# A change to a kernel

A Trainium2 kernel in Tile for eight cores. Each change is traced through the code before it is run; then its result is given, and at the end why.

## The inputs

From the reference program:

~~~python
kernel_name = 'mk_flamingo_gated_d1_seqx_r8_c419df'
~~~

The reference program's inputs, by name, type and shape, before any split over the cores:

~~~text
x: bfloat16 [8, 256, 128]
ctx_1024: bfloat16 [8, 512, 128]
g_xattn: bfloat16 [1]
g_ffn: bfloat16 [1]
L0_xattn_ln_gamma: bfloat16 [128]
L0_xattn_ln_beta: bfloat16 [128]
L0_xattn_w_q: bfloat16 [128, 1024]
L0_xattn_w_kv: bfloat16 [128, 2048]
L0_xattn_w_out: bfloat16 [1024, 128]
L0_xattn_b_out: bfloat16 [128]
L0_xattn_gate: bfloat16 [1]
L0_ffn_gate_w: bfloat16 [128, 8]
L0_ffn_w1: bfloat16 [8, 128, 512]
L0_ffn_w2: bfloat16 [8, 512, 128]
~~~

## The kernel

This version passes the check below.

~~~python
import math
from concourse import bass, mybir
from concourse.libnrt import PhysicalAddress, get_dma_mask_from_physical, logical_to_physical_core_id
_AX = ("core_a", "core_b", "hbm")
F32 = mybir.dt.float32
BF = mybir.dt.bfloat16
I32 = mybir.dt.int32
ACT = mybir.ActivationFunctionType
ALU = mybir.AluOpType
ENG = mybir.EngineType
X = mybir.AxisListType.X
def input_shard_spec():
    return {"x": (_AX, None, None), "ctx_1024": (_AX, None, None)}
def kernel(tc, ins, outs):
    nc = tc.nc
    out = outs[0]
    V, S, G, T = nc.vector, nc.scalar, nc.gpsimd, nc.tensor
    NP = 8
    CAP = 160.0
    EPS = 1e-5
    with (
        tc.sbuf_pool(name="const", bufs=1) as cp,
        tc.sbuf_pool(name="work", bufs=3) as wp,
        tc.psum_pool(name="ps_s", bufs=2) as pss,
        tc.psum_pool(name="ps_j", bufs=3) as psj,
        tc.psum_pool(name="ps_o", bufs=1) as pso,
        tc.manual_schedule(engines={ENG.PE, ENG.Activation, ENG.DVE}),
    ):
        S.preload_act_table_set("natural_log_exp_and_others")
        x_sb = cp.tile([128, 2, 128], BF, name="x_sb")
        ctx_sb = cp.tile([128, 4, 128], BF, name="ctx_sb")
        wq = cp.tile([128, 1024], BF, name="wq")
        wk = cp.tile([128, 1024], BF, name="wk")
        wv = cp.tile([128, 1024], BF, name="wv")
        wo = cp.tile([128, 8, 128], BF, name="wo")
        w1 = cp.tile([128, 8, 512], BF, name="w1")
        w2 = cp.tile([128, 8, 4, 128], BF, name="w2")
        gw = cp.tile([128, 8], BF, name="gw")
        gb = cp.tile([128, 2], BF, name="gb")
        brow = cp.tile([1, 128], BF, name="brow")
        gts = cp.tile([128, 3], BF, name="gts")
        nc.sync.dma_start(out=x_sb[:], in_=ins["x"][0].rearrange("(p q) d -> p q d", q=2))
        nc.scalar.dma_start(out=ctx_sb[:], in_=ins["ctx_1024"][0].rearrange("(p k) d -> p k d", k=4))
        nc.sync.dma_start(out=wk[:], in_=ins["L0_xattn_w_kv"][:, 0:1024])
        nc.scalar.dma_start(out=gb[:, 0:1], in_=ins["L0_xattn_ln_gamma"][:].unsqueeze(1))
        nc.scalar.dma_start(out=gb[:, 1:2], in_=ins["L0_xattn_ln_beta"][:].unsqueeze(1))
        nc.sync.dma_start(out=wq[:], in_=ins["L0_xattn_w_q"][:, :])
        nc.sync.dma_start(out=wv[:], in_=ins["L0_xattn_w_kv"][:, 1024:2048])
        nc.sync.dma_start(out=wo[:], in_=ins["L0_xattn_w_out"].rearrange("(c p) d -> p c d", p=128))
        nc.sync.dma_start(out=w1[:], in_=ins["L0_ffn_w1"].rearrange("e d f -> d e f"))
        nc.sync.dma_start(out=w2[:], in_=ins["L0_ffn_w2"].rearrange("e (p c) d -> p e c d", c=4))
        ident = cp.tile([128, 128], BF, name="ident")
        tri_i = cp.tile([128, 128], BF, name="tri_i")
        tri_s = cp.tile([128, 128], BF, name="tri_s")
        ones = cp.tile([128, 128], BF, name="ones")
        warm = cp.tile([128, 512], BF, name="warm")
        wgt = cp.tile([128, 2, 8], F32, name="wgt")
        eps2 = cp.tile([128, 1], F32, name="eps2")
        eps16 = cp.tile([128, 1], F32, name="eps16")
        every = cp.tile([128, 8, 256], BF, name="every")
        allc = cp.tile([1, 8, 8], F32, name="allc")
        rmask = cp.tile([1, 8, 8], F32, name="rmask")
        vaug = cp.tile([128, 4, 16, 66], BF, name="vaug")
        V.memset(ones[:], 1.0)
        V.memset(warm[:], 0.0)
        V.memset(eps2[:], EPS * EPS)
        V.memset(eps16[:], EPS * 16384.0)
        V.memset(vaug[:, :, :, 64:65], 1.0)
        G.affine_select(out=ident[:], in_=ones[:], compare_op=ALU.is_equal, fill=0.0, base=0, pattern=[[-1, 128]], channel_multiplier=1)
        G.dma_start(out=gts[:, 0:1], in_=ins["g_xattn"][:].partition_broadcast(128))
        G.dma_start(out=gts[:, 1:2], in_=ins["L0_xattn_gate"][:].partition_broadcast(128))
        G.dma_start(out=gts[:, 2:3], in_=ins["g_ffn"][:].partition_broadcast(128))
        G.dma_start(out=brow[:], in_=ins["L0_xattn_b_out"][:].unsqueeze(0))
        G.dma_start(out=gw[:], in_=ins["L0_ffn_gate_w"][:, :])
        pid = nc.partition_id()
        tabd = nc.inline_tensor(_rank_table(), name="rank_table")
        G.dma_start(out=rmask[:], in_=tabd[bass.ds(pid, 1), :].rearrange("a (r e) -> a r e", e=8))
        G.affine_select(out=tri_i[:], in_=ones[:], compare_op=ALU.is_ge, fill=0.0, base=0, pattern=[[1, 128]], channel_multiplier=-1)
        G.affine_select(out=tri_s[:], in_=ones[:], compare_op=ALU.is_gt, fill=0.0, base=0, pattern=[[1, 128]], channel_multiplier=-1)
        G.iota(wgt[:], pattern=[[0, 2], [-1, 8]], base=8, channel_multiplier=0, allow_small_or_imprecise_dtypes=True)
        G.memset(allc[:], 0.0)
        G.memset(every[:], 0.0)
        wt_ps = psj.tile([128, 512], F32, name="wt_ps", tag="pj")
        for i in range(5):
            T.matmul(wt_ps[:], ones[:], warm[:], start=True, stop=True)
        ctxT = cp.tile([128, 512], BF, name="ctxT")
        tp = psj.tile([128, 4, 128], BF, name="tp", tag="pj")
        for k in range(4):
            T.transpose(tp[:, k, :], ctx_sb[:, k, :], ident[:])
        st = cp.tile([128, 2, 6], F32, name="st")
        mv = cp.tile([128, 2, 2], F32, name="mv")
        r1 = cp.tile([128, 2], F32, name="r1")
        xh = cp.tile([128, 2, 128], BF, name="xh")
        for q in range(2):
            V.bn_stats(st[:, q, :], x_sb[:, q, :])
        for q in range(2):
            V.bn_aggr(mv[:, q, :], st[:, q, :])
        S.activation(r1[:], mv[:, :, 1], ACT.Ln, bias=eps2[:], scale=1.0 + EPS)
        S.activation(r1[:], r1[:], ACT.Exp, scale=-0.5)
        gbf = cp.tile([128, 2], F32, name="gbf")
        V.tensor_copy(ctxT[:], tp[:].rearrange("p a b -> p (a b)"))
        for q in range(2):
            V.tensor_scalar(xh[:, q, :], x_sb[:, q, :], mv[:, q, 0:1], r1[:, q:q + 1], op0=ALU.subtract, op1=ALU.mult)
        V.tensor_copy(gbf[:], gb[:])
        xT = cp.tile([128, 256], BF, name="xT")
        qT = cp.tile([128, NP, 256], BF, name="qT")
        kT = cp.tile([128, NP, 512], BF, name="kT")
        def proj_k(p, ev=None):
            a = psj.tile([128, 512], F32, name="kq", tag="pj")
            T.matmul(a[:], wk[:, p * 128:(p + 1) * 128], ctxT[:], start=True, stop=True)
            (ev or V.tensor_copy)(kT[:, p, :], a[:])
        def proj_q(p, ev=None):
            b = psj.tile([128, 2, 256], F32, name="qq", tag="pj")
            for i in range(2):
                T.matmul(b[:, i], wq[:, (p + i) * 128:(p + i + 1) * 128], xT[:], start=True, stop=True)
            (ev or V.tensor_copy)(qT[:, p:p + 2, :], b[:])
        def proj_v(half, k, ev=None):
            a = psj.tile([128, 8, 64], F32, name="vv", tag="pj")
            T.matmul(a[:], ctxT[:, k * 128:(k + 1) * 128], wv[:, half * 512:half * 512 + 512], start=True, stop=True)
            (ev or V.tensor_copy)(vaug[:, k, half * 8:half * 8 + 8, 0:64], a[:])
        proj_k(0)
        tx = psj.tile([128, 2, 128], BF, name="tx", tag="pj")
        for q in range(2):
            T.transpose(tx[:, q, :], xh[:, q, :], ident[:])
        V.tensor_scalar(xT[:], tx[:].rearrange("p a b -> p (a b)"), gbf[:, 0:1], gbf[:, 1:2], op0=ALU.mult, op1=ALU.add)
        proj_q(0, S.copy)
        op = pso.tile([128, 2, 128], F32, name="op", tag="op")
        recall = cp.tile([128, NP, 2, 2, 1], F32, name="recall")
        pts, pvs, ats = {}, {}, {}
        def scores(p, kh):
            sc = pss.tile([128, 2, 2, 256], F32, name="sc", tag="sc")
            for i in range(2):
                kc = kh * 2 + i
                for h in range(2):
                    T.matmul(sc[:, h, i, :], kT[h * 64:h * 64 + 64, p, kc * 128:(kc + 1) * 128], qT[h * 64:h * 64 + 64, p, :], start=True, stop=True)
            pt = wp.tile([128, 2, 2, 256], BF, name="pt", tag="pt")
            S.activation(pt[:], sc[:], ACT.Exp, scale=0.125)
            pts[p, kh] = pt
        def pvmm(p, kh):
            if kh == 0:
                pvs[p] = psj.tile([128, 2, 2, 65], F32, name="pv", tag="pj")
            pv, pt = pvs[p], pts[p, kh]
            for i in range(2):
                kc = kh * 2 + i
                for h in range(2):
                    for q in range(2):
                        first = kh == 0 and i == 0 and h == 0 and q == 0
                        T.matmul(pv[:, q, h, :], pt[:, h, i, q * 128:(q + 1) * 128], vaug[:, kc, 2 * p + h, 0:65], start=first, stop=(kc == 3), skip_group_check=True)
            if kh == 1:
                V.reciprocal(recall[:, p], pv[:, :, :, 64:65])
                at = wp.tile([128, 2, 2, 64], BF, name="at", tag="at")
                V.tensor_tensor(at[:], pv[:, :, :, 0:64], recall[:, p].to_broadcast([128, 2, 2, 64]), op=ALU.mult)
                ats[p] = at
        def outp(p):
            at = ats[p]
            ta = psj.tile([128, 2, 128], BF, name="ta", tag="pj")
            for q in range(2):
                T.transpose(ta[:, q, :], at[:, q, :, :].rearrange("p h d -> p (h d)"), ident[:])
            aT = wp.tile([128, 2, 128], BF, name="aT", tag="aT")
            V.tensor_copy(aT[:], ta[:])
            ats[p] = aT
        def outmm(p):
            if p == 0:
                for q in range(2):
                    T.matmul(op[:, q, :], ones[0:1, :], brow[:], start=(q == 0), stop=False, skip_group_check=True)
            aT = ats[p]
            for q in range(2):
                T.matmul(op[:, q, :], aT[:, q, :], wo[:, p, :], start=False, stop=(p == NP - 1), skip_group_check=True)
        scores(0, 0)
        proj_k(1)
        scores(0, 1)
        proj_v(0, 0)
        proj_v(0, 1)
        extra = {
            (0, 0): [lambda: proj_v(0, 2), lambda: proj_v(0, 3), lambda: proj_k(2)],
            (0, 1): [lambda: proj_q(2)],
            (1, 0): [lambda: proj_k(3)],
            (1, 1): [lambda: proj_v(1, 0)],
            (2, 0): [lambda: proj_k(4)],
            (2, 1): [lambda: proj_q(4), lambda: proj_v(1, 1)],
            (3, 0): [lambda: proj_k(5)],
            (3, 1): [lambda: proj_v(1, 2), lambda: proj_v(1, 3)],
            (4, 0): [lambda: proj_k(6)],
            (4, 1): [lambda: proj_q(6)],
            (5, 0): [lambda: proj_k(7)],
        }
        for p in range(NP):
            pvmm(p, 0)
            if p + 1 < NP:
                scores(p + 1, 0)
            if p > 0:
                outp(p - 1)
            for f in extra.get((p, 0), []):
                f()
            pvmm(p, 1)
            if p + 1 < NP:
                scores(p + 1, 1)
            for f in extra.get((p, 1), []):
                f()
            if p == 3:
                tg = cp.tile([128, 3], F32, name="tg")
                S.activation(tg[:], gts[:], ACT.Exp, scale=2.0)
                V.tensor_scalar_add(tg[:], tg[:], 1.0)
                V.reciprocal(tg[:], tg[:])
                V.tensor_scalar(tg[:], tg[:], -2.0, 1.0, op0=ALU.mult, op1=ALU.add)
                gx = cp.tile([128, 1], F32, name="gx")
                V.tensor_mul(gx[:], tg[:, 0:1], tg[:, 1:2])
            if p > 0:
                outmm(p - 1)
        outp(NP - 1)
        outmm(NP - 1)
        g1 = cp.tile([128, NP * 4], F32, name="g1")
        g2 = cp.tile([128, NP * 4], F32, name="g2")
        good = cp.tile([128, 1], F32, name="good")
        goodb = cp.tile([128, 1], BF, name="goodb")
        ngood = cp.tile([1, 1], I32, name="ngood")
        rcf = recall[:].rearrange("p a b c d -> p (a b c d)")
        V.tensor_scalar(g1[:], rcf, 1e-30, None, op0=ALU.is_ge)
        V.scalar_tensor_tensor(g2[:], rcf, 1e30, g1[:], op0=ALU.is_le, op1=ALU.mult, accum_out=good[:])
        G.tensor_copy(goodb[:], good[:])
        gp = psj.tile([1, 1], F32, name="gp", tag="pj")
        T.matmul(gp[:], goodb[:], ones[:, 0:1], start=True, stop=True)
        S.copy(ngood[:], gp[:])
        x2 = cp.tile([128, 2, 128], F32, name="x2")
        sm = cp.tile([128, 2], F32, name="sm")
        xcb = cp.tile([128, 2, 128], BF, name="xcb")
        xcT = cp.tile([128, 2, 128], BF, name="xcT")
        def post(src):
            for q in range(2):
                V.scalar_tensor_tensor(x2[:, q, :], src[:, q, :], gx[:], x_sb[:, q, :], op0=ALU.mult, op1=ALU.add, accum_out=sm[:, q:q + 1])
            for q in range(2):
                V.tensor_scalar(xcb[:, q, :], x2[:, q, :], 128.0, sm[:, q:q + 1], op0=ALU.mult, op1=ALU.subtract)
            tn = psj.tile([128, 2, 128], BF, name="tn", tag="pj")
            for q in range(2):
                T.transpose(tn[:, q, :], xcb[:, q, :], ident[:])
            V.tensor_copy(xcT[:], tn[:])
        post(op)
        flag = nc.values_load(ngood[:], min_val=0, max_val=128 * NP * 4)
        with tc.If(flag < 128 * NP * 4):
            _exact_attention(tc, nc, cp, pss, psj, NP, qT, kT, vaug, wo, brow, ones, ident, post)
        st2 = cp.tile([128, 2, 6], F32, name="st2")
        mv2 = cp.tile([128, 2, 2], F32, name="mv2")
        r2 = cp.tile([128, 2], F32, name="r2")
        xcf = cp.tile([128, 2, 128], F32, name="xcf")
        xl = cp.tile([128, 2, 128], BF, name="xl")
        xlT = cp.tile([128, 2, 128], BF, name="xlT")
        hps, hbs, yps = {}, {}, {}
        def ffn1(e):
            h = pss.tile([128, 4, 256], F32, name="h", tag="sc")
            hb = wp.tile([128, 4, 256], BF, name="hb", tag="hb")
            for c in range(4):
                T.matmul(h[:, c, :], w1[:, e, c::4], xcT[:].rearrange("p a b -> p (a b)"), start=True, stop=True)
            S.activation(hb[:, 0:2], h[:, 0:2], ACT.Relu)
            V.tensor_scalar_max(hb[:, 2:4], h[:, 2:4], 0.0)
            hbs[e] = hb
        def ffn2(e):
            yp = psj.tile([128, 2, 128], F32, name="yp", tag="pj")
            hb = hbs[e]
            n = 0
            for c in range(4):
                for q in range(2):
                    T.matmul(yp[:, q, :], hb[:, c, q * 128:(q + 1) * 128], w2[:, e, c, :], start=(n == 0), stop=(c == 3), skip_group_check=True)
                    n += 1
            yps[e] = yp
        yacc = cp.tile([128, 2, 128], F32, name="yacc")
        ohf = cp.tile([128, 2, 8], F32, name="ohf")
        oh = cp.tile([128, 2, 8], BF, name="oh")
        def comb(e):
            yp = yps[e]
            for q in range(2):
                if e == 0:
                    V.tensor_scalar(yacc[:, q, :], yp[:, q, :], ohf[:, q, e:e + 1], None, op0=ALU.mult)
                else:
                    V.scalar_tensor_tensor(yacc[:, q, :], yp[:, q, :], ohf[:, q, e:e + 1], yacc[:, q, :], op0=ALU.mult, op1=ALU.add)
        for q in range(2):
            V.tensor_scalar(xcf[:, q, :], x2[:, q, :], 128.0, sm[:, q:q + 1], op0=ALU.mult, op1=ALU.subtract)
        V.tensor_tensor(xl[:], xcf[:], xcb[:], op=ALU.subtract)
        ffn1(0)
        tl = psj.tile([128, 2, 128], BF, name="tl", tag="pj")
        for q in range(2):
            T.transpose(tl[:, q, :], xl[:, q, :], ident[:])
        V.tensor_copy(xlT[:], tl[:])
        lg = psj.tile([128, 2, 8], F32, name="lg", tag="pj")
        ffn1(1)
        for q in range(2):
            T.matmul(lg[:, q, :], xcT[:, q, :], gw[:], start=(q == 0), stop=False, skip_group_check=True)
            T.matmul(lg[:, q, :], xlT[:, q, :], gw[:], start=False, stop=(q == 1), skip_group_check=True)
        mx = cp.tile([128, 2, 1], F32, name="mx")
        V.reduce_max(mx[:], lg[:], axis=X)
        ls = cp.tile([128, 2, 8], F32, name="ls")
        V.tensor_tensor(ls[:], lg[:], mx[:].to_broadcast([128, 2, 8]), op=ALU.subtract)
        eq = cp.tile([128, 2, 8], F32, name="eq")
        V.scalar_tensor_tensor(eq[:], ls[:], 0.0, wgt[:], op0=ALU.is_ge, op1=ALU.mult)
        m2 = cp.tile([128, 2, 1], F32, name="m2")
        V.reduce_max(m2[:], eq[:], axis=X)
        V.tensor_tensor(oh[:], wgt[:], m2[:].to_broadcast([128, 2, 8]), op=ALU.is_equal)
        V.tensor_copy(ohf[:], oh[:])
        cn = psj.tile([128, 8], F32, name="cn", tag="pj")
        ffn2(0)
        for q in range(2):
            T.matmul(cn[:], ones[:], oh[:, q, :], start=(q == 0), stop=(q == 1))
        cnt = cp.tile([1, 8], F32, name="cnt")
        V.tensor_copy(cnt[:], cn[0:1, :])
        with tc.collective(replica_groups=[list(range(8))], shared_outs=[allc[:]], sems=1) as cc:
            inc = cc.remote_dma_broadcast_einops(allc[:], cnt[:], remote_sem=cc.sems[0], repeat="R p c -> S p R c")
            cc.wait_inc(cc.sems[0], inc, acquire=[allc[:]])
        for q in range(2):
            V.bn_stats(st2[:, q, :], x2[:, q, :])
        for q in range(2):
            V.bn_aggr(mv2[:, q, :], st2[:, q, :])
        S.activation(r2[:], mv2[:, :, 1], ACT.Ln, bias=eps16[:], scale=16384.0)
        S.activation(r2[:], r2[:], ACT.Exp, scale=-0.5)
        pe = cp.tile([128, 2, 8], F32, name="pe")
        pr = cp.tile([128, 2], F32, name="pr")
        for q in range(2):
            S.activation(pe[:, q], ls[:, q], ACT.Exp, scale=r2[:, q:q + 1], accum_out=pr[:, q:q + 1])
        for e in range(2, 8):
            ffn1(e)
            comb(e - 2)
            ffn2(e - 1)
            if e == 3:
                V.reciprocal(pr[:], pr[:])
                V.tensor_mul(pr[:], pr[:], r2[:])
                V.tensor_scalar_mul(pr[:], pr[:], tg[:, 2:3])
            if e == 6:
                om = cp.tile([1, 8, 8], F32, name="om")
                V.tensor_mul(om[:], allc[:], rmask[:])
                off = cp.tile([1, 8], BF, name="off")
                offl = cp.tile([1, 8], BF, name="offl")
                offf = cp.tile([1, 8], F32, name="offf")
                V.reduce_sum(offf[:], om[:].rearrange("a r e -> a e r"), axis=X)
                V.tensor_copy(off[:], offf[:])
                V.tensor_sub(offl[:], offf[:], off[:])
        cu = psj.tile([128, 2, 8], F32, name="cu", tag="pj")
        for q in range(2):
            T.matmul(cu[:, q, :], ones[0:1, :], off[:], start=(q == 0), stop=False, skip_group_check=True)
            T.matmul(cu[:, q, :], ones[0:1, :], offl[:], start=False, stop=False, skip_group_check=True)
            T.matmul(cu[:, q, :], tri_i[:], oh[:, q, :], start=False, stop=False, skip_group_check=True)
            T.matmul(cu[:, q, :], tri_i[:] if q == 1 else tri_s[:], oh[:, 1 - q, :], start=False, stop=True, skip_group_check=True)
        ps_ = cp.tile([128, 2, 8], F32, name="ps_")
        pos = cp.tile([128, 2, 1], F32, name="pos")
        wt = cp.tile([128, 2], F32, name="wt")
        comb(6)
        V.tensor_mul(ps_[:], cu[:], ohf[:])
        V.reduce_sum(pos[:], ps_[:], axis=X)
        V.scalar_tensor_tensor(wt[:], pos[:, :, 0], CAP, pr[:], op0=ALU.is_le, op1=ALU.mult)
        ffn2(7)
        comb(7)
        y = cp.tile([128, 2, 128], BF, name="y")
        for q in range(2):
            V.scalar_tensor_tensor(y[:, q, :], yacc[:, q, :], wt[:, q:q + 1], x2[:, q, :], op0=ALU.mult, op1=ALU.add)
        yf = y[:].rearrange("p q d -> p (q d)")
        with tc.collective(replica_groups=[list(range(8))], shared_outs=[every[:]], sems=1) as cc:
            for arm in tc.SwitchCoreId([mybir.EngineType.Pool], n=128):
                r = arm.logical % 8
                dst = logical_to_physical_core_id(arm.logical - r)
                pa = PhysicalAddress.from_phys(dst)
                mask = get_dma_mask_from_physical(int(arm) % 128, dst)
                cc.remote_dma(every[:, r, :], yf, remote_sem=cc.sems[0], pid=pa.pnc, routing_id=pa.rid, dma_engine_mask=mask)
                if r == 0:
                    total = 0
                    for rr in range(8):
                        src = logical_to_physical_core_id(arm.logical + rr)
                        total += bin(get_dma_mask_from_physical(src, dst)).count("1")
                    cc.wait_inc(cc.sems[0], total, acquire=[every[:]])
        nc.sync.dma_start(out=out[:, :, :].rearrange("r (p q) d -> p r (q d)", q=2), in_=every[:])
def _exact_attention(tc, nc, cp, pss, psj, NP, qT, kT, vaug, wo, brow, ones, ident, post):
    V, S, T = nc.vector, nc.scalar, nc.tensor
    kp = cp.tile([128, 512], BF, name="f_kp")
    qp = cp.tile([128, 256], BF, name="f_qp")
    vp = cp.tile([128, 4, 2, 66], BF, name="f_vp")
    wop = cp.tile([128, 128], BF, name="f_wop")
    acc = cp.tile([128, 2, 128], F32, name="f_acc")
    at = cp.tile([128, 2, 2, 64], BF, name="f_at")
    aT = cp.tile([128, 2, 128], BF, name="f_aT")
    mx = cp.tile([128, 1], F32, name="f_mx")
    rl = cp.tile([128, 1], F32, name="f_rl")
    pf = cp.tile([128, 4, 128], BF, name="f_pf")
    pT = cp.tile([128, 4, 128], BF, name="f_pT")
    b = psj.tile([128, 2, 128], F32, name="f_b", tag="pj")
    for q in range(2):
        T.matmul(b[:, q, :], ones[0:1, :], brow[:], start=True, stop=True)
    V.tensor_copy(acc[:], b[:])
    with tc.For_i(0, NP) as i:
        V.tensor_copy(kp[:], kT[:, bass.ds(i, 1), :].rearrange("p a b -> p (a b)"))
        V.tensor_copy(qp[:], qT[:, bass.ds(i, 1), :].rearrange("p a b -> p (a b)"))
        V.tensor_copy(vp[:], vaug[:, :, bass.ds(i * 2, 2), :])
        V.tensor_copy(wop[:], wo[:, bass.ds(i, 1), :].rearrange("p a b -> p (a b)"))
        for q in range(2):
            for h in range(2):
                hs = slice(h * 64, h * 64 + 64)
                sc = pss.tile([128, 512], F32, name="f_sc", tag="sc")
                T.matmul(sc[:], qp[hs, q * 128:(q + 1) * 128], kp[hs, :], start=True, stop=True)
                V.reduce_max(mx[:], sc[:], axis=X)
                V.tensor_scalar_mul(mx[:], mx[:], -0.125)
                S.activation(pf[:].rearrange("p a b -> p (a b)"), sc[:], ACT.Exp, bias=mx[:], scale=0.125)
                tp = psj.tile([128, 4, 128], BF, name="f_tp", tag="pj")
                for k in range(4):
                    T.transpose(tp[:, k, :], pf[:, k, :], ident[:])
                V.tensor_copy(pT[:], tp[:])
                pv = psj.tile([128, 65], F32, name="f_pv", tag="pj")
                for k in range(4):
                    T.matmul(pv[:], pT[:, k, :], vp[:, k, h, 0:65], start=(k == 0), stop=(k == 3))
                V.reciprocal(rl[:], pv[:, 64:65])
                V.tensor_scalar(at[:, q, h, :], pv[:, 0:64], rl[:], None, op0=ALU.mult)
        ta = psj.tile([128, 2, 128], BF, name="f_ta", tag="pj")
        for q in range(2):
            T.transpose(ta[:, q, :], at[:, q, :, :].rearrange("p h d -> p (h d)"), ident[:])
        V.tensor_copy(aT[:], ta[:])
        o = psj.tile([128, 2, 128], F32, name="f_o", tag="pj")
        for q in range(2):
            T.matmul(o[:, q, :], aT[:, q, :], wop[:], start=True, stop=True)
        V.tensor_add(acc[:], acc[:], o[:])
    post(acc)
def _rank_table():
    import numpy as np
    t = np.zeros((8, 64), np.float32)
    for r in range(8):
        t[r, : r * 8] = 1.0
    return t
~~~

## The check

Each version is built for the chip and then run in the instruction-level simulator with its race detector on. The run must end, and the outputs must be finite and agree with the reference within bounds. A version can fail by a data race, a semaphore race, a deadlock, NaN or inf, wrong values, a read of memory that it has not written, or a refusal by the build. The simulator fills memory that was never written with NaN and refuses most reads of bytes that still belong to an earlier tile. Tile gives a tile its slot at its first write; tiles of one tag take their slots in the order in which the code first writes them, while other ready work may be reordered; a deadlock over slots is found when the kernel is built. The race detector takes semaphore waits and drains, with what follows from them, as order. Queue order serves between TensorE's matmuls and transposes, except in the row-tile case below; on another engine it does not order a compute instruction's write after an earlier compute instruction's read, whatever the distance. It also counts as data races, when nothing orders them, two engines on one PSUM bank and 32-partition quadrant, reads included; two matmuls from different row tiles of one tiling mode into one bank and quadrant; and two Pool instructions in which different Q7 cores both read or both write the same 16 partitions, the cores being counted from each operand's start partition. A wait on an engine's compute instruction covers its earlier compute instructions. Most reads of SBUF or PSUM bytes last written under another tensor's name are refused, padding included.

## Change 1, to the kernel above

~~~diff
--- before.py
+++ after.py
@@ -236,7 +236,7 @@
             V.tensor_copy(xcT[:], tn[:])
         post(op)
         flag = nc.values_load(ngood[:], min_val=0, max_val=128 * NP * 4)
-        with tc.If(flag < 128 * NP * 4):
+        with tc.If(flag >= 128 * NP * 4):
             _exact_attention(tc, nc, cp, pss, psj, NP, qT, kT, vaug, wo, brow, ones, ident, post)
         st2 = cp.tile([128, 2, 6], F32, name="st2")
         mv2 = cp.tile([128, 2, 2], F32, name="mv2")
~~~

### Trace

1. The diff has one hunk. It turns `tc.If(flag < 128 * NP * 4)` into `tc.If(flag >= 128 * NP * 4)`. No shape, tag, bank or semaphore line is edited. The hunk alters which values of `ngood` let `_exact_attention` run, and so touches what that function uses: the `f_*` tiles, tags "sc" and "pj", `qT`, `kT`, `vaug`, `wo`, and the second `post`.

2. What is `flag` on ordinary inputs? `recall` holds 8·2·2 = 32 reciprocals per partition. `g1` is 1 where the value is at least 1e-30, and `g2` keeps that 1 where it is at most 1e30. `good` is then 32, exact in bf16. The matmul with `ones[:, 0:1]` sums 128 partitions: 128·32 = 4096, and `128 * NP * 4` = 4096. With sane softmax sums, the old test 4096 < 4096 is false and the body is skipped. The new test 4096 >= 4096 is true, so the body runs on every core. The bound `max_val=4096` does not make the test constant.

3. Does the body still build? It was emitted under the old condition with the same tiles. PSUM: "sc" has 2 slots of 4096 B (4 banks), "pj" 3 banks, "op" 1 bank, 8 in all. `f_sc` is 512·4 = 2048 B inside a 4096 B slot; `f_b` and `f_o` are 1024 B, and `f_tp` is 4·128·2 = 1024 B. Nothing grows.

4. Do row tiles collide in `f_sc`? For h=0 the operands lie on partitions 0–63, for h=1 on 64–127. Each trip of q and h takes a new `f_sc`, so the two row tiles write different slots. The order is (q0,h0), (q0,h1), (q1,h0), (q1,h1); with two slots the third reuses the first only after its `reduce_max` and Exp readers release it. Those readers are ordered by Tile through `mx`, the bias of the activation. No bank conflict appears.

5. Do the PSUM flags hold? `b[:, q, :]` uses `start=True` for q=0 and q=1 in one bank. The second clears bits, not data, as the Trainium skill says of PSUM, and neither region is accumulated afterwards. `pv` starts at k=0 and stops at k=3. The result is `acc` = bias plus eight head-pair products, the same mathematics as `op`. `post(acc)` overwrites `x2`, `sm`, `xcb` and `xcT` before the feed-forward part reads them, so the values should agree within rounding.

6. Are the sources of the loop copies fully written? `kp` for i=0, 3 and 7 reads `kT[:, i, :]`, written whole by `proj_k(0)` to `proj_k(7)`. `qp` reads `qT`, written in pairs by `proj_q(0)`, `(2)`, `(4)` and `(6)`. `wop` reads `wo`, loaded whole.

7. The fourth copy is `V.tensor_copy(vp[:], vaug[:, :, bass.ds(i * 2, 2), :])`. `vaug` is `[128, 4, 16, 66]`, and the copy takes all columns 0 to 65. Writers: `proj_v` writes `vaug[:, k, half * 8:half * 8 + 8, 0:64]`, columns 0–63. `V.memset(vaug[:, :, :, 64:65], 1.0)` writes column 64. Column 65 has no writer anywhere in the printed code.

8. Did any earlier read touch column 65? `pvmm` reads `vaug[:, kc, 2 * p + h, 0:65]`, columns 0–64. So on the old route the pad column was never read. On the first trip, i=0, the copy now reads heads 0 and 1, four key chunks, column 65: 8 bf16 elements per partition that nothing wrote. They hold the NaN fill.

9. Does a later line make that harmless? The matmul uses `vp[:, k, h, 0:65]`, so the pad does not reach `pv` or the output. That protects the final numbers, but not the read itself: the check refuses such a copy's read of memory that the version has not written.

10. The remaining places: the tail after the body reads `xcT`, `x2` and `sm`, all rewritten by `post`. All eight cores take the same branch, so the collectives still match.

11. Ranking: the arithmetic of the exact route looks sound, and no race or slot cycle was found. The read of `vaug` column 65 comes on the first loop trip and is certain on every schedule once the branch is taken. The forecast is a refusal for reading never-written memory; the residual doubt is that the NaN pad is copied but never consumed.

Verdict before the run: it reads memory that it has not written, or goes out of bounds (chance of passing: 17 in 100).

### Result

The version read memory that it had not written, or went out of bounds.

~~~text
concourse.bass_interp.WorkerFailure: Worker process crashed during simulation: 1 (exit code 1), 2 (exit code 1), 3 (exit code 1), 4 (exit code 1), 5 (exit code 1), 6 (exit code 1), 7 (exit code 1), 8 (exit code 1)
Worker 1 raised RuntimeError: Attempt to read data for sbuf tensor vaug_145 (id: 29) accessed memory that's partially uninitialized
(The other workers' errors are in this exception's `raised`, and on stderr.)
~~~

## Trying a fix

Steps 7 to 9 found it: the refused sbuf tensor vaug_145 is `vaug`, partially uninitialized in column 65, which the copy into `vp` takes. Widening the memset to 64:66 writes that pad once for every head and leaves the loop and the inverted test as they are.

~~~diff
--- before.py
+++ after.py
@@ -66,5 +66,5 @@
         V.memset(eps2[:], EPS * EPS)
         V.memset(eps16[:], EPS * 16384.0)
-        V.memset(vaug[:, :, :, 64:65], 1.0)
+        V.memset(vaug[:, :, :, 64:66], 1.0)
         G.affine_select(out=ident[:], in_=ones[:], compare_op=ALU.is_equal, fill=0.0, base=0, pattern=[[-1, 128]], channel_multiplier=1)
         G.dma_start(out=gts[:, 0:1], in_=ins["g_xattn"][:].partition_broadcast(128))
~~~

Columns 0 to 63 come from `proj_v` and 64 to 65 from the memset, so every byte of the copy is written. The matmul still reads 0:65, so no value changes, and no space is added. The remaining risk is a fault in the exact route that the stop hid: a race in the loop, or rounding that moves a routing choice. Both look unlikely. Chance of passing: 85 in 100.

The patched version passed the check.

The run confirms that writing column 65 ends the refusal and that the exact route, now taken, agrees with the reference; it was not run on a chip. The patch removes what the check refused: the copy reads only written bytes. No value that the kernel uses changes, so the patch only quiets the check; on a chip the pad was never used. It keeps the whole change and gives up nothing but one more column in the memset. Limiting the copy and its destination to `0:65` is another place to mend.

## Why change 1 failed

The deciding rule, that most reads of memory the version has not written, a copy's like this one included, are refused even where the bytes are never used, comes from the check and the message. The same copy stands in the passing kernel; there the old test was false on these inputs, so the body was skipped. A chip would not be harmed: the copy moves each element to its own place, and the matmul leaves the stray column out. Only the checker objects.

The trace in hindsight. The forecast was right. Step 7 decided it by listing the writers of `vaug`; step 2 had established that the branch is taken, and step 8 that the copy reaches the pad. The result settles the doubt left in step 11: a pad that is copied but never consumed is refused all the same. Steps 4 and 5, on the slots of `f_sc` and on the arithmetic of the exact route, are consistent with the pass of the patched version, which still carries the `>=` test and those lines.

To carry over. When a change makes a previously skipped branch run, check every read in that branch against the bytes actually written, padding included, even where later lines discard the padding.
